# A change to a kernel

A Trainium2 kernel in raw Bass. Each change is traced through the code before it is run; then its result is given, and at the end why.

## The inputs

The reference program's inputs, by name, type and shape:

~~~text
x: float32 [4, 512, 256]
condB_theta: float32 [4]
condB_phi: float32 [4]
itok_B_34_63: int32 [4]
fside_Bx16xSxS_0: float32 [4, 16, 512, 512]
mask_Bx1xSxS_bk0: bool [4, 1, 512, 512]
L1_cond_W_ada: float32 [256, 512]
L1_cond_b_ada: float32 [512]
L1_cond_Wq: float32 [256, 256]
L1_cond_bq: float32 [256]
L1_cond_Wk: float32 [256, 256]
L1_cond_bk: float32 [256]
L1_cond_Wv: float32 [256, 256]
L1_cond_bv: float32 [256]
L1_cond_Wo: float32 [256, 256]
L1_cond_bo: float32 [256]
L1_cond_W1: float32 [256, 1024]
L1_cond_b1: float32 [1024]
L1_cond_W2: float32 [1024, 256]
L1_cond_b2: float32 [256]
L1_cond_g2: float32 [256]
L1_cond_beta2: float32 [256]
~~~

## The kernel

This version passes the check below. Parts that the changes do not touch are left out, as marked.

~~~python
from contextlib import ExitStack
import math
import numpy as np
import concourse.bass as bass
from concourse import mybir
F32 = mybir.dt.float32
BF16 = mybir.dt.bfloat16
I32 = mybir.dt.int32
U8 = mybir.dt.uint8
U32 = mybir.dt.uint32
ALU = mybir.AluOpType
ACT = mybir.ActivationFunctionType
B, S, D, H, DH, F = 4, 512, 256, 16, 16, 1024
P = 128
NT = S // P
TILES = B * NT
NC = D // P
NF = F // P
QUADS = H // 4
HALF = 2 * P
HALVES = 2 * QUADS
UNITS = 8 * HALVES
LOADS = UNITS // 4
RING = 4
NSB = 4
NSC = 8
LEAD = 3
VW = 32
ONE = DH
EPS = 1e-5
MASKED = -1e30
LOWEST = -3.0e38
INV_2PI = 1.0 / (2.0 * math.pi)
ROUND = 12582912.0
TWO_PI_A = 6.28125
TWO_PI_B = float(np.float32(np.round((2.0 * math.pi - TWO_PI_A) * 2**22) / 2**22))
TWO_PI_C = 2.0 * math.pi - TWO_PI_A - TWO_PI_B
PI_IN = 3.1415925
TERMS = [(0, 0), (0, 1), (1, 0), (1, 1), (0, 2), (2, 0)]
ROWS = len(TERMS) * DH
MOVES = 2
STORES = []
for term, (of_q, of_k) in enumerate(TERMS):
    STORES += [(of_q, term, 0, 4)] if of_q == of_k else [(of_q, term, 0, 2), (of_k, term, 2, 4)]
SIN_E, COS_E, COS_T, SIN_T, COS_P, SIN_P, ANGLES = 0, 4, 8, 12, 16, 20, 24
C_ID, C_FREQ, C_TURN, C_PHASE, C_ALL = 0, P, P + 1, P + 1 + 24, P + 1 + 48
SLICE_AT = [19, 26, 33, 40]
OUT_AT = [6, 14]
PV_AT, COPY_AT, CTX_TURN_AT, DENOM_AT, DIVIDE_AT = 5, 8, 11, 12, 12
V_COPY_AT = 9
ON_PE = 3
POOL_MASKS = 3 * HALVES
def constants():
    c = np.zeros((P, C_ALL), np.float32)
    c[:, C_ID:C_ID + P] = np.eye(P, dtype=np.float32)
    step = np.float32(-math.log(10000.0) / (P - 1))
    c[:, C_FREQ] = np.exp(np.arange(P, dtype=np.float32) * step)
    for at in (COS_E, COS_T, COS_P):
        c[:, C_TURN + at:C_TURN + at + 4] = 0.25
        c[:, C_PHASE + at:C_PHASE + at + 4] = math.pi / 2
    return c
def rotate_then_attend_then_feed_forward(nc, x, theta, phi, timestep, bias, mask, w_ada, b_ada, wq, bq, wk, bk,
                                         wv, bv, wo, bo, w1, b1, w2, b2, g2, beta2, const, out):
    ctx = ExitStack()
    with ctx:
        def sb(name, shape, dt=F32):
            return ctx.enter_context(nc.sbuf_tensor(name, shape, dt))
        def sem(name):
            return ctx.enter_context(nc.semaphore(name))
        term_rows = nc.dram_tensor("term_rows", (4, P, len(TERMS), S), BF16, kind="Internal").ap()
        bank_s = [ctx.enter_context(nc.psum_tensor(f"bank_s{i}", [P, S], F32)) for i in range(NSB)]
        bank_t = [ctx.enter_context(nc.psum_tensor(f"bank_t{i}", [P, S], F32)) for i in range(2)]
        bank_c = ctx.enter_context(nc.psum_tensor("bank_c", [P, S], F32))
        bank_m = ctx.enter_context(nc.psum_tensor("bank_m", [P, S], F32))
        pair = [bank_c, bank_m]
        bank_ctx = bank_c[:, 0:HALF]
        bank_ctx_t = bank_c[:, HALF:2 * HALF]
        ring = sb("ring", [P, RING, 2, 2, S])
        probs = sb("probs", [P, 2, 4, NT, HALF])
        scores = sb("scores", [P, NSC, S])
        stack_q = sb("stack_q", [ROWS, 2, 4, S], BF16)
        stack_k = sb("stack_k", [ROWS, 2, 4, S], BF16)
        parts = sb("parts", [P, 3, 4, S], BF16)
        qk_full = sb("qk_full", [P, 4, P])
        qk_rest = sb("qk_rest", [P, 4, P])
        x_now = sb("x_now", [P, 2, D])
        xT = sb("xT", [P, 2, NC, P])
        X = sb("X", [P, TILES, D])
        V = sb("V", [P, NT, H, VW])
        V_next = sb("V_next", [P, NT, H, DH])
        mask_add = sb("mask_add", [P, TILES, S], BF16)
        ctx_raw = sb("ctx_raw", [P, 2, HALF])
        ctx_sum = sb("ctx_sum", [P, 2, 4])
        ctx_tok = sb("ctx_tok", [P, NT, D])
        ctxT = sb("ctxT", [P, NC, S])
        cst = sb("cst", [P, C_ALL])
        w_qk = sb("w_qk", [P, NC, 2 * D])
        w_v = sb("w_v", [P, NC, D])
        w_o = sb("w_o", [P, NC, D])
        b_qk = sb("b_qk", [P, 4])
        bv_row = sb("bv_row", [P, D])
        bo_row = sb("bo_row", [P, D])
        b2_row = sb("b2_row", [P, D])
# ... lines 104 to 176 left out
        v_proj = sem("v_proj")
        v_out = sem("v_out")
        cast1 = sem("cast1")
        rest1 = sem("rest1")
# ... lines 181 to 198 left out
        wo_bias = sem("wo_bias")
        y_done = sem("y_done")
        h_done = sem("h_done")
        h_turned = sem("h_turned")
# ... lines 203 to 207 left out
        o_done = sem("o_done")
        FREE_S, FREE_SC, FREE_T, FREE_P, FREE_C, FREE_R, FREE_G, FREE_1 = NSB, NSC, 2, 2, 1, 2, 4, 1
        def unit(u):
            blk, j, q = u // 8, u % 8 // 2, u % 2
            return blk, j, 2 * (blk % 2) + q
        def block_at(u, after):
            return (u - after) // 8 - 1 if (u - after) % 8 == 0 else None
        def left_over(after):
            return [of for of in range(HALVES) if 8 * (of + 1) + after >= UNITS]
        def by_act(u):
            return u % 4 == 2
        def ff_bank(f):
            return (bank_t + bank_s[2:4])[f % 4]
        block = ctx.enter_context(nc.Block())
        @block.sync
        def _(sp):
            sp.dma_start(cst[:, :], const).then_inc(angles_in, 16)
            for src, at in ((timestep, None), (theta, COS_T), (theta, SIN_T), (phi, COS_P), (phi, SIN_P)):
                dst = t_int[:, :] if at is None else angle[:, at:at + B]
                sp.dma_start(dst, src.rearrange("(o b) -> o b", o=1).broadcast_to([P, B])).then_inc(angles_in, 16)
            sp.dma_start(x_raw[:, 0:NT, :], x[0].rearrange("(t p) d -> p t d", p=P)).then_inc(x_in[0], 16)
# ... lines 229 to 243 left out
            sp.dma_start(beta2_col[:, :], beta2).then_inc(rows_in, 16)
            def load_bias(b, c, first=False):
                if not first:
                    sp.wait_ge(summed, b * UNITS + 4 * (c - RING) + 4 + FREE_S)
                blk, h = c // 2, 4 * (c // 4) + 2 * (c % 2)
                q0 = HALF * (blk % 2)
                src = bias[b] if first else bias[bass.ds(b, 1)].rearrange("o h q k -> (o h) q k")
                for i in range(2):
                    sp.dma_start(ring[:, c % RING, i, :, :], src[h + i, q0:q0 + HALF, :].rearrange("(t p) k -> p t k", p=P))\
                        .then_inc(bias_in[c % RING], 16)
            def await_all(*pairs):
                pairs = [(s, n if isinstance(n, int) else sp.snap(n)) for s, n in pairs]
                for s, n in pairs:
                    sp.wait_ge(s, n)
            def store_parts(b, some):
                split = NT * (b + 1)
                if 0 in some:
                    before = [] if isinstance(b, int) and b == 0 else [(stacked[i], b * (2 * MOVES * 16)) for i in range(2)]
                    await_all((rest2, split), (cast2, split), *before)
                for i in some:
                    part, term, lo, hi = STORES[i]
                    sp.dma_start(term_rows[lo:hi, :, term, :].rearrange("m p n -> p m n"), parts[:, part, lo:hi, :]).then_inc(stored, 16)
            def stack(b, g, first=False):
                through = [] if first else [(qk_done, b * UNITS + 16 * (g - 1))]
                in_dram = [(stored, b * (16 * len(STORES)) + 16 * len(STORES))] if g == 0 else []
                await_all(*through, *in_dram)
                r = 64 * (g % 2)
                for dst, m in ((stack_q, g // 2), (stack_k, 2 + g // 2)):
                    sp.dma_start(dst[:, g % 2, :, :], term_rows[m, r:r + 64].rearrange("(h d) s n -> (d s) h n", h=4))\
                        .then_inc(stacked[g % 2], 16)
            for c in range(RING):
                load_bias(0, c, first=True)
            store_parts(0, range(len(STORES)))
            stack(0, 0, first=True)
            stack(0, 1, first=True)
            def batch(b, last):
                for c in range(RING, LOADS + RING):
                    if c < LOADS:
                        load_bias(b, c)
                    elif not last:
                        load_bias(b + 1, c - LOADS)
                    if c == 6:
                        stack(b, 2)
                    if c == 10:
                        stack(b, 3)
                    if not last:
                        if c == 15:
                            store_parts(b + 1, range(0, 5))
                        if c == 16:
                            store_parts(b + 1, range(5, len(STORES)))
                        if c == 17:
                            stack(b + 1, 0)
                if not last:
                    stack(b + 1, 1)
# ... lines 298 to 303 left out
            for b in range(B):
                for t in range(NT):
                    sp.wait_ge(o_done, NT * b + t + 1 + FREE_1)
                    sp.dma_start(out[b, P * t:P * t + P, :], o_sb[:, b % 2, t, :]).then_inc(out_in[b % 2], 16)
            for i in range(2):
                sp.wait_ge(out_in[i], 16 * TILES // 2)
        @block.gpsimd
        def _(pool):
            pool.memset(eps[:, :], EPS).then_inc(ready, 1)
            pool.memset(V[:, :, :, :], 0.0).then_inc(ready, 1)
            pool.wait_ge(ready, 2)
            pool.memset(V[:, :, :, ONE:ONE + 1], 1.0).then_inc(ready, 1)
            pool.wait_ge(angles_in, 16 * 6)
            pool.tensor_copy(ident_half[:, :], ident).then_inc(ready, 1)
            def mask_bias(b, c, h):
                if h == 0:
                    pool.wait_ge(bias_in[c % RING], (b * (LOADS // RING) + c // RING + 1) * 32)
                    pool.tensor_tensor(pool_spare[:, c % RING:c % RING + 1], eps[:, :], eps[:, :], ALU.add)
                q = 2 * (c // 2 % 2)
                src = ring[:, c % RING, h, :, :]
                pool.tensor_tensor(src, src, mask_add[:, bass.ds(b * NT + q, 2), :], ALU.add).then_inc(masked, 1)
            def first_rest(s, t):
                pool.wait_ge(qk_out, s + 1)
                pool.wait_ge(cast1, s + 1)
                pool.wait_ge(cast2, s)
                pool.wait_ge(rest2, s)
                pool.tensor_tensor(qk_rest[:, :, :], qk_full[:, :, :], parts[:, 0, :, P * t:P * t + P], ALU.subtract)\
                    .then_inc(rest1, 1)
            def second_rest(s, t):
                pool.wait_ge(rest1, s + 1)
                pool.wait_ge(cast2, s + 1)
                pool.tensor_tensor(parts[:, 2, :, P * t:P * t + P], qk_rest[:, :, :], parts[:, 1, :, P * t:P * t + P],
                                   ALU.subtract).then_inc(rest2, 1)
            def mask_load(b, c):
                for h in range(2):
                    if 2 * (c % 2) + h != ON_PE:
                        mask_bias(b, c, h)
            pool.wait_ge(mask_done, 1)
            for c in range(2):
                mask_load(0, c)
            for t in range(NT):
                first_rest(t, t)
                second_rest(t, t)
            pool.wait_ge(mask_done, 2)
            def batch(b, last):
                for c in range(2, LOADS + 2):
                    if c < LOADS:
                        mask_load(b, c)
                    elif not last:
                        mask_load(b + 1, c - LOADS)
                    for t, at in enumerate(SLICE_AT):
                        if not last:
                            if c == at // 4 + 2:
                                first_rest((b + 1) * NT + t, t)
                            if c == at // 4 + 3:
                                second_rest((b + 1) * NT + t, t)
            with pool.Fori(0, B - 1) as b:
                batch(b, False)
            batch(B - 1, True)
            pool.wait_ge(rows_in, 16 * 6)
            with pool.Fori(0, B) as b:
                pool.wait_ge(y_done, B * 2 + FREE_1)
                pool.wait_ge(o_done, b * NT + FREE_1)
                pool.tensor_tensor(yb, X[:, bass.ds(b * NT, NT), :],
                                   b2_row[:, :].rearrange("p (o d) -> p o d", o=1).broadcast_to([P, NT, D]),
                                   ALU.add).then_inc(yb_done, 1)
        @block.scalar
        def _(act):
            act.wait_ge(angle_step, 10)
            act.activation(sincos[:, :], angle[:, :], ACT.Sin).then_inc(sin_done, 1)
            act.wait_ge(sin_done, 1)
            act.activation(emb[:, :], sincos[:, SIN_E:COS_E + B], ACT.Silu).then_inc(silu_done, 1)
            def cosines(b):
                act.wait_ge(x_in[b], 16)
                for pair, at in ((0, COS_T), (2, COS_P)):
                    src, dst = (v[:, NT * b:NT * b + NT, :].rearrange("p t (n e) -> p (t n) e", e=4)[:, :, pair:pair + 2]
                                for v in (x_raw, X))
                    act.activation(dst, src, ACT.Copy, scale=sincos[:, at + b:at + b + 1]).then_inc(cos_part, 1)
            def deviations(lo, hi):
                act.wait_ge(aggr_done, hi)
                act.activation(sd[:, lo:hi], meanvar[:, lo:hi, 1], ACT.Sqrt, bias=eps[:, 0:1]).then_inc(sd_done, 1)
            def masks(lo, hi):
                act.activation(mask_add[:, lo:hi, :], mask_raw[:, lo:hi, :], ACT.Copy, scale=MASKED).then_inc(mask_done, 1)
            cosines(0)
            act.wait_ge(ready, 1)
            deviations(0, NT)
            act.wait_ge(proj_in, 16 * 6)
            act.activation(w_qk[:, :, 0:D], w_qk[:, :, 0:D], ACT.Copy, scale=DH ** -0.5).then_inc(wscaled, 1)
            act.activation(b_qk[:, 0:2], b_qk[:, 0:2], ACT.Copy, scale=DH ** -0.5).then_inc(wscaled, 1)
            def copy_x(s, t):
                if not isinstance(s, int) or s > 1:
                    act.wait_ge(x_turned, s - 1)
                src = X[:, bass.ds(s, 1), :].rearrange("p o d -> p (o d)")
                act.activation(x_now[:, t % 2, :], src, ACT.Copy).then_inc(x_copied, 1)
            def copy_xT(s, t, bank):
                act.wait_ge(x_turned, s + 1)
                if not isinstance(s, int) or s > 1:
                    act.wait_ge(v_proj, s - 1)
                act.activation(xT[:, t % 2, :, :], bank[:, 0:NC * P].rearrange("p (c n) -> p c n", c=NC), ACT.Copy)\
                    .then_inc(xT_out, 1)
            def cast_first(s, t, b, first=False):
                act.wait_ge(qk_out, s + 1)
                if t == 0 and not first:
                    act.wait_ge(stored, b * (16 * len(STORES)))
                act.activation(parts[:, 0, :, P * t:P * t + P], qk_full[:, :, :], ACT.Copy).then_inc(cast1, 1)
            def cast_second(s, t):
                act.wait_ge(rest1, s + 1)
                act.activation(parts[:, 1, :, P * t:P * t + P], qk_rest[:, :, :], ACT.Copy).then_inc(cast2, 1)
# ... lines 412 to 418 left out
            for t in range(NT):
                cast_first(t, t, 0, first=True)
                if t + 2 < NT:
                    copy_x(t + 2, t + 2)
                cast_second(t, t)
                if t + 2 < NT:
                    copy_xT(t + 2, t + 2, pair[t % 2])
            for b in range(1, B):
                cosines(b)
            deviations(NT, TILES)
            masks(NT, TILES)
            def shift_act(b, u):
                act.wait_ge(summed, b * UNITS + u + 1 + FREE_S)
                act.activation(scores[:, u % NSC, :], scores[:, u % NSC, :], ACT.Identity, scale=-1.0,
                               bias=row_max[:, u % NSC:u % NSC + 1]).then_inc(shifted_act, 1)
            def exp(b, u):
                blk, j, q = unit(u)
                if u % 8 == 0:
                    act.wait_ge(pv_done, b * HALVES + blk - 2 + 1 + FREE_P)
                act.wait_ge(turned, b * UNITS + u + 1 + FREE_SC)
                act.activation(probs[:, blk % 2, j, :, P * (q % 2):P * (q % 2) + P],
                               bank_t[u % 2][:, :].rearrange("p (k q) -> p k q", k=NT), ACT.Exp,
                               scale=-1.0 if by_act(u) else 1.0).then_inc(exped, 1)
            def copy_ctx(b, blk):
                act.wait_ge(pv_done, b * HALVES + blk + 1 + FREE_P)
                act.wait_ge(ctx_turned, b * HALVES + blk - 2 + 1 + FREE_R)
                act.activation(ctx_raw[:, blk % 2, :], bank_ctx, ACT.Copy).then_inc(ctx_out, 1)
            def copy_back(b, i):
                act.wait_ge(back_turned, b * 2 + i + 1 + FREE_1)
                act.wait_ge(wo_done, b * 2 + FREE_1)
                act.activation(ctxT[:, :, HALF * i:HALF * i + HALF],
                               bank_m[:, :].rearrange("p (c n) -> p c n", c=NC), ACT.Copy).then_inc(back_out, 1)
            def batch(b, first, last):
                for u in range(UNITS):
                    if u + 1 < UNITS and by_act(u + 1):
                        shift_act(b, u + 1)
                    exp(b, u)
                    of = block_at(u, COPY_AT)
                    if of is not None and of >= 0:
                        copy_ctx(b, of)
                    elif of is not None and not first:
                        copy_ctx(b - 1, HALVES + of)
                    if u == V_COPY_AT:
                        act.wait_ge(v_out, (b + 1) * NT)
                        act.wait_ge(ready, 3)
                        act.wait_ge(pv_done, b * HALVES + FREE_P)
                        act.activation(V[:, :, :, 0:DH], V_next[:, :, :, :], ACT.Copy).then_inc(v_moved, 1)
                    if not first and u in (OUT_AT[0], OUT_AT[1]):
                        copy_back(b - 1, OUT_AT.index(u))
                    if not last:
                        for t, at in enumerate(SLICE_AT):
                            s = (b + 1) * NT + t
                            if u == at - 4:
                                if t == 0 and first:
                                    act.wait_ge(normed, TILES)
                                copy_x(s, t)
                            if u == at - 1:
                                copy_xT(s, t, bank_m)
                            if u == at + 1:
                                cast_first(s, t, b + 1)
                            if u == at + 3:
                                cast_second(s, t)
            batch(0, True, False)
            with act.Fori(1, B - 1) as b:
                batch(b, False, False)
            batch(B - 1, False, True)
            for of in left_over(COPY_AT):
                copy_ctx(B - 1, of)
            copy_back(B - 1, 0)
            copy_back(B - 1, 1)
            act.wait_ge(aggr_done, 2 * TILES)
            act.activation(sd2[:, :], meanvar2[:, :, 1], ACT.Sqrt, bias=eps[:, 0:1]).then_inc(sd_done, 1)
            act.wait_ge(rows_in, 16 * 6)
            def copy_hT(b):
                for c in range(NC):
                    act.wait_ge(h_turned, b * NC + c + 1)
                    if c == 0:
                        act.wait_ge(ff1_done, b * NF)
                    act.activation(hT[:, c, :], bank_s[c][:, :], ACT.Identity, scale=g2_col[:, c:c + 1],
                                   bias=beta2_col[:, c:c + 1]).then_inc(hT_out, 1)
            def feed(b, last):
                for f in range(NF):
                    act.wait_ge(ff1_done, b * NF + f + 1)
                    if f == 0:
                        act.wait_ge(ff2_done, b * NT + FREE_1)
                    act.activation(gT[:, f, :], ff_bank(f)[:, :], ACT.Gelu_apprx_sigmoid, bias=b1_col[:, f:f + 1])\
                        .then_inc(gelu_done, 1)
                if not last:
                    copy_hT(b + 1)
            copy_hT(0)
            with act.Fori(0, B - 1) as b:
                feed(b, False)
            feed(B - 1, True)
        @block.tensor
        def _(pe):
            pe.wait_ge(wide_done, 1)
            pe.wait_ge(ada_in, 32)
            for b in range(B):
                for c in range(NC):
                    mm = pe.matmul(bank_s[b][:, :], emb_wide[:, c * B + b, :], w_ada_sb[:, c, :],
                                   start=(c == 0), stop=(c == NC - 1))
                mm.then_inc(emb_done, 1)
            def slice_turn(s, t, bank, y_before):
                pe.wait_ge(x_copied, s + 1)
                if y_before is None:
                    if s > 1:
                        pe.wait_ge(v_out, s - 1)
                else:
                    pe.wait_ge(v_out, s)
                    pe.wait_ge(y_done, y_before + FREE_1)
                for c in range(NC):
                    mm = pe.transpose(bank[:, P * c:P * c + P], x_now[:, t % 2, P * c:P * c + P], ident)
                mm.then_inc(x_turned, 1)
            def slice_qk(s, t, bank):
                pe.wait_ge(xT_out, s + 1)
                for m in range(4):
                    for c in range(NC):
                        mm = pe.matmul(bank[:, P * m:P * m + P], w_qk[:, c, P * m:P * m + P], xT[:, t % 2, c, :],
                                       start=(c == 0), stop=(c == NC - 1))
                mm.then_inc(qk_proj, 1)
            def slice_v(s, t, bank):
                pe.wait_ge(qk_out, s + 1)
                for c in range(NC):
                    mm = pe.matmul(bank[:, 0:D], xT[:, t % 2, c, :], w_v[:, c, :], start=(c == 0), stop=(c == NC - 1))
                mm.then_inc(v_proj, 1)
            pe.wait_ge(proj_in, 16 * 6)
            pe.wait_ge(wscaled, 2)
            slice_turn(0, 0, pair[0], None)
            slice_turn(1, 1, pair[1], None)
            slice_qk(0, 0, pair[0])
            for t in range(NT):
                if t + 1 < NT:
                    slice_qk(t + 1, t + 1, pair[1 - t % 2])
                slice_v(t, t, pair[t % 2])
                if t + 2 < NT:
                    slice_turn(t + 2, t + 2, pair[t % 2], None)
            pe.wait_ge(v_out, NT)
            pe.wait_ge(ready, 4)
            def qk(b, u):
                blk, j, q = unit(u)
                g = blk // 2
                pe.wait_ge(summed, b * UNITS + u - NSB + 1 + FREE_S)
                if u % 16 == 0:
                    pe.wait_ge(stacked[g % 2], (b * 2 + g // 2 + 1) * (MOVES * 16))
                mm = pe.matmul(bank_s[u % NSB][:, :], stack_q[:, g % 2, j, P * q:P * q + P], stack_k[:, g % 2, j, :],
                               start=True, stop=(j != ON_PE))
                if j == ON_PE:
                    at = b * NT + q
                    mask = mask_add[:, at, :] if isinstance(b, int) else mask_add[:, bass.ds(at, 1), :].rearrange("p o k -> p (o k)")
                    mm = pe.matmul(bank_s[u % NSB][:, :], ident_half[:, :], mask, start=False, stop=True)
                mm.then_inc(qk_done, 1)
            def turn(b, u):
                if by_act(u):
                    pe.wait_ge(shifted_act, b * (UNITS // 4) + u // 4 + 1)
                else:
                    pe.wait_ge(shifted, b * (UNITS - UNITS // 4) + u + 1 - (u + 1) // 4)
                pe.wait_ge(exped, b * UNITS + u - 2 + 1 + FREE_T)
                for k in range(NT):
                    mm = pe.transpose(bank_t[u % 2][:, P * k:P * k + P], scores[:, u % NSC, P * k:P * k + P], ident)
                mm.then_inc(turned, 1)
            def pv(b, blk, k):
                if k == 0:
                    pe.wait_ge(exped, b * UNITS + 8 * blk + 8 + FREE_T)
                    pe.wait_ge(ctx_norm, b * HALVES + blk + FREE_1)
                    pe.wait_ge(v_moved, b + 1)
                for j in range(4):
                    mm = pe.matmul(bank_ctx[VW * j:VW * j + VW, :], V[:, k, 4 * (blk // 2) + j, :],
                                   probs[:, blk % 2, j, k, :], start=(k == 0), stop=(k == NT - 1))
                if k == NT - 1:
                    mm.then_inc(pv_done, 1)
            def ctx_turn(b, blk):
                pe.wait_ge(ctx_out, b * HALVES + blk + 1 + FREE_C)
                for q in range(2):
                    mm = pe.transpose(bank_ctx_t[:, P * q:P * q + P], ctx_raw[:, blk % 2, P * q:P * q + P], ident)
                mm.then_inc(ctx_turned, 1)
            def back_turn(b, i):
                pe.wait_ge(ctx_norm, (b + 1) * HALVES - 1 + i + FREE_1)
                if i == 1:
                    pe.wait_ge(y_done, b * 2 + 1 + FREE_1)
                elif isinstance(b, int) and b == B - 1:
                    pe.wait_ge(v_out, B * NT)
                else:
                    pe.wait_ge(v_out, (b + 2) * NT)
                for c in range(NC):
                    for q in range(2):
                        mm = pe.transpose(bank_m[:, P * (2 * c + q):P * (2 * c + q) + P],
                                          ctx_tok[:, 2 * i + q, P * c:P * c + P], ident)
                mm.then_inc(back_turned, 1)
            def project_out(b, i):
                pe.wait_ge(back_out, b * 2 + i + 1)
                for q in range(2):
                    for c in range(NC):
                        at = P * (2 * i + q)
                        mm = pe.matmul(bank_m[:, D * q:D * q + D], ctxT[:, c, at:at + P], w_o[:, c, :],
                                       start=(c == 0), stop=(c == NC - 1))
                mm.then_inc(wo_done, 1)
            def batch(b, first, last):
                for u in range(UNITS):
                    blk, p = u // 8, u % 8
                    if u + LEAD < UNITS:
                        qk(b, u + LEAD)
                    elif not last:
                        qk(b + 1, u + LEAD - UNITS)
                    if u > 0:
                        turn(b, u - 1)
                    elif not first:
                        turn(b - 1, UNITS - 1)
                    of = block_at(u, CTX_TURN_AT)
                    if of is not None and of >= 0:
                        ctx_turn(b, of)
                    elif of is not None and not first:
                        ctx_turn(b - 1, HALVES + of)
                    for k in range(NT):
                        of = block_at(u, PV_AT + k)
                        if of is not None and of >= 0:
                            pv(b, of, k)
                        elif of is not None and not first:
                            pv(b - 1, HALVES + of, k)
                    for i, at in enumerate(OUT_AT):
                        if u == at and not first:
                            back_turn(b - 1, i)
                        if u == at + 2 and not first:
                            project_out(b - 1, i)
                    if not last:
                        for t, at in enumerate(SLICE_AT):
                            s = (b + 1) * NT + t
                            if u == at:
                                slice_turn(s, t, bank_m, b * 2)
                            if u == at + 1:
                                slice_qk(s, t, bank_m)
                            if u == at + 3:
                                slice_v(s, t, bank_m)
            pe.wait_ge(row_done, 2 * B)
            for u in range(LEAD):
                qk(0, u)
            batch(0, True, False)
            with pe.Fori(1, B - 1) as b:
                batch(b, False, False)
            batch(B - 1, False, True)
            turn(B - 1, UNITS - 1)
            for u in range(UNITS, UNITS + CTX_TURN_AT + 1):
                for what, at in [(ctx_turn, CTX_TURN_AT)] + [(pv, PV_AT + k) for k in range(NT)]:
                    of = block_at(u, at)
                    if of is not None and of < HALVES:
                        what(B - 1, of, *([at - PV_AT] if what is pv else []))
            back_turn(B - 1, 0)
            project_out(B - 1, 0)
            back_turn(B - 1, 1)
            project_out(B - 1, 1)
            def turn_h(b):
                for c in range(NC):
                    for t in range(NT):
                        if c == 0:
                            pe.wait_ge(h_done, b * NT + t + 1)
                        if t == 0:
                            pe.wait_ge(hT_out, b * NC)
                        mm = pe.transpose(bank_s[c][:, P * t:P * t + P], h_now[:, t, P * c:P * c + P], ident)
                    mm.then_inc(h_turned, 1)
            def feed(b, last):
                pe.wait_ge(hT_out, (b + 1) * NC)
                for f in range(NF):
                    pe.wait_ge(gelu_done, b * NF + f - 4 + 1 + FREE_G)
                    for c in range(NC):
                        mm = pe.matmul(ff_bank(f)[:, :], w1_sb[:, c, P * f:P * f + P], hT[:, c, :],
                                       start=(c == 0), stop=(c == NC - 1))
                    mm.then_inc(ff1_done, 1)
                if not last:
                    turn_h(b + 1)
                for t in range(NT):
                    if t >= 2:
                        pe.wait_ge(o_done, b * NT + t - 1 + FREE_1)
                    else:
                        pe.wait_ge(o_done, b * NT + FREE_1)
                    for f in range(NF):
                        if t == 0:
                            pe.wait_ge(gelu_done, b * NF + f + 1 + FREE_G)
                        mm = pe.matmul(pair[t % 2][:, 0:D], gT[:, f, P * t:P * t + P], w2_sb[:, f, :],
                                       start=(f == 0), stop=(f == NF - 1))
                    mm.then_inc(ff2_done, 1)
            turn_h(0)
            pe.wait_ge(ffn_in, 32)
            with pe.Fori(0, B - 1) as b:
                feed(b, False)
            feed(B - 1, True)
        @block.vector
        def _(dve):
            for s, n in ((summed, FREE_S), (turned, FREE_SC), (exped, FREE_T), (pv_done, FREE_P), (ctx_out, FREE_C),
                         (ctx_turned, FREE_R), (gelu_done, FREE_G), (ctx_norm, FREE_1), (y_done, FREE_1), (wo_done, FREE_1),
                         (back_turned, FREE_1), (ff2_done, FREE_1), (o_done, FREE_1)):
                dve.sem_inc(s, n)
            steps = [0]
            def step(ins):
                steps[0] += 1
                ins.then_inc(angle_step, 1)
                dve.wait_ge(angle_step, steps[0])
# ... lines 714 to 721 left out
            for part in (TWO_PI_A, TWO_PI_B, TWO_PI_C):
# ... lines 723 to 725 left out
                if part != TWO_PI_C:
                    step(ins)
                else:
                    ins.then_inc(minus_done, 1)
                    dve.wait_ge(minus_done, 1)
# ... lines 731 to 739 left out
            def sines(b):
                for i, (to, fro, s) in enumerate(((0, 1, sincos[:, SIN_T + b:SIN_T + b + 1]), (1, 0, minus[:, SIN_T + b:SIN_T + b + 1]),
                                                  (2, 3, sincos[:, SIN_P + b:SIN_P + b + 1]), (3, 2, minus[:, SIN_P + b:SIN_P + b + 1]))):
                    if i % 2 == 0:
                        dve.wait_ge(cos_part, 2 * b + i // 2 + 1)
                    src, dst = (v[:, NT * b:NT * b + NT, :].rearrange("p t (n e) -> p (t n) e", e=4) for v in (x_raw, X))
                    dve.scalar_tensor_tensor(out=dst[:, :, to], in0=src[:, :, fro], scalar=s, in1=dst[:, :, to],
                                             op0=ALU.mult, op1=ALU.add).then_inc(rotated, 1)
            def statistics(b):
                dve.wait_ge(rotated, 4 * b + 4)
                for i in range(NT * b, NT * b + NT):
                    dve.bn_stats(stats[:, i, :], X[:, i, :]).then_inc(stat_done, 1)
                for i in range(NT * b, NT * b + NT):
                    dve.wait_ge(stat_done, i + 1)
                    dve.bn_aggr(meanvar[:, i, :], stats[:, i, :]).then_inc(aggr_done, 1)
# ... lines 755 to 764 left out
            def reciprocals(lo, hi, n):
                dve.wait_ge(sd_done, n)
                dve.reciprocal(rstd[:, lo:hi], sd[:, lo:hi]).then_inc(rstd_done, 1)
                dve.wait_ge(rstd_done, n)
            reciprocals(0, NT, 1)
            dve.wait_ge(row_done, 2 * B)
            def norm_batch(b):
                for t in range(NT):
                    i = NT * b + t
                    dve.scalar_tensor_tensor(out=X[:, i, :], in0=X[:, i, :], scalar=meanvar[:, i, 0:1],
                                             in1=row_scale[:, b, 0:D], op0=ALU.subtract, op1=ALU.mult).then_inc(centred, 1)
                for t in range(NT):
                    i = NT * b + t
                    dve.wait_ge(centred, i + 1)
                    dve.scalar_tensor_tensor(out=X[:, i, :], in0=X[:, i, :], scalar=rstd[:, i:i + 1],
                                             in1=row_scale[:, b, D:2 * D], op0=ALU.mult, op1=ALU.add).then_inc(normed, 1)
            def qk_bias(s, bank):
                dve.wait_ge(qk_proj, s + 1)
                dve.wait_ge(rest1, s)
                dve.wait_ge(cast1, s)
                dve.tensor_tensor(qk_full[:, :, :], bank[:, :].rearrange("p (m n) -> p m n", m=4),
                                  b_qk[:, :].rearrange("p (m o) -> p m o", o=1).broadcast_to([P, 4, P]), ALU.add)\
                    .then_inc(qk_out, 1)
            def v_bias(s, t, b, bank):
                dve.wait_ge(v_proj, s + 1)
                if t == 0:
                    dve.wait_ge(v_moved, b)
                dve.tensor_tensor(V_next[:, t, :, :], bank[:, 0:D].rearrange("p (h w) -> p h w", h=H),
                                  bv_row[:, :].rearrange("p (h w) -> p h w", h=H), ALU.add).then_inc(v_out, 1)
            norm_batch(0)
            dve.wait_ge(wscaled, 2)
# ... lines 796 to 808 left out
            def await_sum(b, u):
                dve.wait_ge(qk_done, b * UNITS + u + 1)
                blk, j, q = unit(u)
                if j != ON_PE:
                    dve.wait_ge(masked, b * POOL_MASKS + 3 * blk + j + 1)
                dve.wait_ge(turned, b * UNITS + u - NSC + 1 + FREE_SC)
            def sum_max(b, u):
                c = u // 4
                dve.tensor_tensor_reduce(out=scores[:, u % NSC, :], in0=bank_s[u % NSB][:, :],
                                         in1=ring[:, c % RING, u % 4 // 2, u % 2, :], scale=1.0, scalar=LOWEST,
                                         op0=ALU.add, op1=ALU.max, accum_out=row_max[:, u % NSC:u % NSC + 1]).then_inc(summed, 1)
            def shift(b, u, last=False):
                if not by_act(u):
                    dve.wait_ge(summed, b * UNITS + u + 1 + FREE_S)
                if u + 2 < UNITS:
                    await_sum(b, u + 2)
                elif not last:
                    await_sum(b + 1, u + 2 - UNITS)
                if by_act(u):
                    dve.tensor_copy(dve_spare[:, 0:1], eps[:, :])
                else:
                    dve.tensor_scalar(scores[:, u % NSC, :], scores[:, u % NSC, :], row_max[:, u % NSC:u % NSC + 1], None,
                                      ALU.subtract).then_inc(shifted, 1)
            def denominator(b, blk):
                dve.wait_ge(ctx_turned, b * HALVES + blk + 1 + FREE_R)
                dve.reciprocal(ctx_sum[:, :, :], bank_ctx_t.rearrange("p (q h w) -> p q h w", q=2, h=4)[:, :, :, ONE])\
                    .then_inc(ctx_recip, 1)
            def divide(b, blk):
                dve.wait_ge(ctx_recip, b * HALVES + blk + 1)
                if blk == 0:
                    dve.wait_ge(back_turned, b * 2 + FREE_1)
                q0, g = 2 * (blk % 2), blk // 2
                for q in range(2):
                    src = bank_ctx_t[:, P * q:P * q + P].rearrange("p (h w) -> p h w", h=4)[:, :, 0:DH]
                    ins = dve.tensor_tensor(ctx_tok[:, q0 + q, 4 * DH * g:4 * DH * (g + 1)].rearrange("p (h w) -> p h w", h=4),
                                            src, ctx_sum[:, q, :].rearrange("p (h o) -> p h o", o=1).broadcast_to([P, 4, DH]),
                                            ALU.mult)
                ins.then_inc(ctx_norm, 1)
            def residual(b, i):
                src = bank_m[:, :].rearrange("p (q d) -> p q d", q=2)
                dst = X[:, bass.ds(b * NT + 2 * i, 2), :]
                dve.wait_ge(wo_done, b * 2 + i + 1 + FREE_1)
                dve.tensor_tensor(dst, src, dst, ALU.add).then_inc(wo_bias, 1)
                dve.wait_ge(wo_bias, b * 2 + i + 1)
                dve.tensor_tensor(dst, dst, bo_row[:, :].rearrange("p (o d) -> p o d", o=1).broadcast_to([P, 2, D]), ALU.add)\
                    .then_inc(y_done, 1)
            def residual_stats(b, i):
                dve.wait_ge(y_done, b * 2 + i + 1 + FREE_1)
                for q in range(2):
                    at = b * NT + 2 * i + q
                    dve.bn_stats(stats2[:, bass.ds(at, 1), :].rearrange("p o s -> p (o s)"),
                                 X[:, bass.ds(at, 1), :].rearrange("p o s -> p (o s)")).then_inc(stat_done, 1)
            def batch(b, first, last):
                for u in range(UNITS):
                    blk, p = u // 8, u % 8
                    if first and u < 2:
                        await_sum(b, u)
                    sum_max(b, u)
                    if u > 0:
                        shift(b, u - 1, last)
                    elif not first:
                        shift(b - 1, UNITS - 1)
                    for what, at in ((denominator, DENOM_AT), (divide, DIVIDE_AT)):
                        of = block_at(u, at)
                        if of is not None and of >= 0:
                            what(b, of)
                        elif of is not None and not first:
                            what(b - 1, HALVES + of)
                    for i, at in enumerate(OUT_AT):
                        if u == at + 3 and not first:
                            residual(b - 1, i)
                        if u == at + 4 and not first:
                            residual_stats(b - 1, i)
                    if not last:
                        for t, at in enumerate(SLICE_AT):
                            s = (b + 1) * NT + t
                            if u == at + 2:
                                qk_bias(s, bank_m)
                            if u == at + 4:
                                v_bias(s, t, b + 1, bank_m)
            batch(0, True, False)
            with dve.Fori(1, B - 1) as b:
                batch(b, False, False)
            batch(B - 1, False, True)
            shift(B - 1, UNITS - 1, True)
            for blk in left_over(DIVIDE_AT):
                denominator(B - 1, blk)
                divide(B - 1, blk)
            for i in range(2):
                residual(B - 1, i)
            for i in range(2):
                residual_stats(B - 1, i)
            for i in range(TILES):
                dve.wait_ge(stat_done, TILES + i + 1)
                dve.bn_aggr(meanvar2[:, i, :], stats2[:, i, :]).then_inc(aggr_done, 1)
            dve.wait_ge(sd_done, 3)
            dve.reciprocal(rstd2[:, :], sd2[:, :]).then_inc(rstd_done, 1)
            dve.wait_ge(rstd_done, 3)
            def normalise(b):
                dve.wait_ge(h_turned, b * NC)
                for t in range(NT):
                    at = b * NT + t
                    dve.tensor_scalar(h_now[:, t, :], X[:, bass.ds(at, 1), :].rearrange("p o d -> p (o d)"),
                                      meanvar2[:, bass.ds(at, 1), 0], rstd2[:, bass.ds(at, 1)],
                                      ALU.subtract, ALU.mult).then_inc(h_done, 1)
            def finish(b):
                dve.wait_ge(yb_done, b + 1)
                for t in range(NT):
                    dve.wait_ge(ff2_done, b * NT + t + 1 + FREE_1)
                    dve.tensor_tensor(o_sb[:, b % 2, t, :], pair[t % 2][:, 0:D], yb[:, t, :], ALU.add).then_inc(o_done, 1)
            normalise(0)
            for b in range(B):
                if b + 1 < B:
                    normalise(b + 1)
                if b >= 2:
                    dve.wait_ge(out_in[b % 2], 16 * NT * (b // 2))
                finish(b)
_INS = ["x", "condB_theta", "condB_phi", "itok_B_34_63", "fside_Bx16xSxS_0", "mask_Bx1xSxS_bk0",
        "L1_cond_W_ada", "L1_cond_b_ada", "L1_cond_Wq", "L1_cond_bq", "L1_cond_Wk", "L1_cond_bk",
        "L1_cond_Wv", "L1_cond_bv", "L1_cond_Wo", "L1_cond_bo", "L1_cond_W1", "L1_cond_b1",
        "L1_cond_W2", "L1_cond_b2", "L1_cond_g2", "L1_cond_beta2"]
_COLUMNS = ["bq", "bk", "b1", "g2", "beta2"]
def kernel(**inputs):
    import concourse.bacc as bacc
    from concourse.bass_utils import run_bass_kernel_spmd as run
    nc = bacc.Bacc("TRN2", target_bir_lowering=False, num_devices=1)
    arrays, args = {}, []
    for name in _INS + ["constants"]:
        a = np.ascontiguousarray(constants() if name == "constants" else inputs[name])
        if a.dtype == np.bool_:
            a = a.view(np.uint32)
# ... lines 940 to 942 left out
        args.append(nc.dram_tensor(f"in_{name}", a.shape, mybir.dt.from_np(a.dtype), kind="ExternalInput").ap())
    out = nc.dram_tensor("out", (B, S, D), F32, kind="ExternalOutput").ap()
# ... lines 945 to 948 left out
~~~

## The check

Each version is built for the chip and then run in the instruction-level simulator with its race detector on. The run must end, and the outputs must be finite and agree with the reference within bounds. A version can fail by a data race, a semaphore race, a deadlock, NaN or inf, wrong values, a read of memory that it has not written, or a refusal by the build. The simulator fills memory that was never written with NaN and refuses most reads of bytes that still belong to an earlier tile.

## Change 1, to the kernel above

~~~diff
--- before.py
+++ after.py
@@ -44,10 +44,12 @@
     STORES += [(of_q, term, 0, 4)] if of_q == of_k else [(of_q, term, 0, 2), (of_k, term, 2, 4)]
 SIN_E, COS_E, COS_T, SIN_T, COS_P, SIN_P, ANGLES = 0, 4, 8, 12, 16, 20, 24
 C_ID, C_FREQ, C_TURN, C_PHASE, C_ALL = 0, P, P + 1, P + 1 + 24, P + 1 + 48
-SLICE_AT = [19, 26, 33, 40]
-OUT_AT = [6, 14]
-PV_AT, COPY_AT, CTX_TURN_AT, DENOM_AT, DIVIDE_AT = 5, 8, 11, 12, 12
+SLICE_AT = [3, 22, 29, 36]
+OUT_AT = [11, 16]
+PV_AT, COPY_AT, CTX_TURN_AT, DENOM_AT, DIVIDE_AT = 6, 8, 11, 14, 14
 V_COPY_AT = 9
+SLICES_FIRST = sum(at < OUT_AT[0] for at in SLICE_AT)
+QK_BIAS_AT, CAST_AT, SLICE_V_AT, V_BIAS_AT, RESIDUAL_AT = 4, 3, 4, 7, 5
 ON_PE = 3
 POOL_MASKS = 3 * HALVES
 def constants():
@@ -353,9 +355,9 @@
                         mask_load(b + 1, c - LOADS)
                     for t, at in enumerate(SLICE_AT):
                         if not last:
-                            if c == at // 4 + 2:
+                            if c == at // 4 + 3:
                                 first_rest((b + 1) * NT + t, t)
-                            if c == at // 4 + 3:
+                            if c == at // 4 + 4:
                                 second_rest((b + 1) * NT + t, t)
             with pool.Fori(0, B - 1) as b:
                 batch(b, False)
@@ -468,15 +470,15 @@
                     if not last:
                         for t, at in enumerate(SLICE_AT):
                             s = (b + 1) * NT + t
-                            if u == at - 4:
+                            if u == at - 3:
                                 if t == 0 and first:
                                     act.wait_ge(normed, TILES)
                                 copy_x(s, t)
                             if u == at - 1:
                                 copy_xT(s, t, bank_m)
-                            if u == at + 1:
+                            if u == at + CAST_AT:
                                 cast_first(s, t, b + 1)
-                            if u == at + 3:
+                            if u == at + CAST_AT + 2:
                                 cast_second(s, t)
             batch(0, True, False)
             with act.Fori(1, B - 1) as b:
@@ -525,7 +527,8 @@
                         pe.wait_ge(v_out, s - 1)
                 else:
                     pe.wait_ge(v_out, s)
-                    pe.wait_ge(y_done, y_before + FREE_1)
+                    if t >= SLICES_FIRST:
+                        pe.wait_ge(y_done, y_before + FREE_1)
                 for c in range(NC):
                     mm = pe.transpose(bank[:, P * c:P * c + P], x_now[:, t % 2, P * c:P * c + P], ident)
                 mm.then_inc(x_turned, 1)
@@ -598,7 +601,7 @@
                 elif isinstance(b, int) and b == B - 1:
                     pe.wait_ge(v_out, B * NT)
                 else:
-                    pe.wait_ge(v_out, (b + 2) * NT)
+                    pe.wait_ge(v_out, (b + 2) * NT + (0 if isinstance(b, int) and b == B - 2 else SLICES_FIRST))
                 for c in range(NC):
                     for q in range(2):
                         mm = pe.transpose(bank_m[:, P * (2 * c + q):P * (2 * c + q) + P],
@@ -646,7 +649,7 @@
                                 slice_turn(s, t, bank_m, b * 2)
                             if u == at + 1:
                                 slice_qk(s, t, bank_m)
-                            if u == at + 3:
+                            if u == at + SLICE_V_AT:
                                 slice_v(s, t, bank_m)
             pe.wait_ge(row_done, 2 * B)
             for u in range(LEAD):
@@ -875,16 +878,16 @@
                         elif of is not None and not first:
                             what(b - 1, HALVES + of)
                     for i, at in enumerate(OUT_AT):
-                        if u == at + 3 and not first:
+                        if u == at + RESIDUAL_AT and not first:
                             residual(b - 1, i)
-                        if u == at + 4 and not first:
+                        if u == at + RESIDUAL_AT + 1 and not first:
                             residual_stats(b - 1, i)
                     if not last:
                         for t, at in enumerate(SLICE_AT):
                             s = (b + 1) * NT + t
-                            if u == at + 2:
+                            if u == at + QK_BIAS_AT:
                                 qk_bias(s, bank_m)
-                            if u == at + 4:
+                            if u == at + V_BIAS_AT:
                                 v_bias(s, t, b + 1, bank_m)
             batch(0, True, False)
             with dve.Fori(1, B - 1) as b:
~~~

### Trace

1. The diff, in order.
 - Schedule constants: `SLICE_AT` becomes 3, 22, 29, 36 and `OUT_AT` 11, 16. `PV_AT` is 6, `DENOM_AT` and `DIVIDE_AT` are 14. New offsets appear, and `SLICES_FIRST` is 1.
 - Pool: the two rests of a slice come one load `c` later relative to `at // 4` (`qk_rest`, `parts`, `rest1`, `rest2`).
 - ACT: `copy_x` moves to at-3, `cast_first` to at+3, `cast_second` to at+5.
 - PE `slice_turn`: slice 0 drops its `y_done` wait on `bank_m`.
 - PE `back_turn`: the `v_out` target gains 1, except for b == B-2.
 - PE `slice_v` moves to at+4.
 - DVE: residual to OUT+5, its statistics to OUT+6, `qk_bias` to at+4, `v_bias` to at+7.

2. Constants. UNITS = 64, HALVES = 8, NT = 4. Only 3 is below 11, so `SLICES_FIRST` = 1 holds as an integer. No new buffer or operand arises; the constants reposition existing instructions and targets, and `SLICES_FIRST` drops slice 0's `y_done` wait.

3. Does slice 0 overwrite `bank_m` under another user? In batch b, PE reaches `slice_turn(4(b+1), 0, bank_m, 2b)` at u = 3. It waits `v_out` >= 4(b+1), so slice 3 of the previous group has been read out. That slice's own turn, with t >= 1, waited for `y_done`, so the previous output projection was read out before it. For b = 0, `v_out` >= 4 covers the prologue slice 3 that used `pair[1]`, which is `bank_m`. The removed wait is covered by `pe.wait_ge(v_out, s)`.

4. Who takes `bank_m` next? `back_turn(b-1, 0)` at u = 11 waits `v_out` >= (b+1)·4 + 1.
 - b = 1: the target is 9, the count after slice 8, which is slice 0 of batch 2.
 - b = 2: the target is 13, after slice 12.
 - b = 3: the argument is the int 2 = B-2, so the target is 16 and no slice follows. With +1 the target would be 17, never reached; the conditional avoids that.
 - The tail `back_turn(3, 0)` waits 16.
 `back_turn(·, 1)` at u = 16 waits for the first residual's `y_done`. Slice 1 at u = 22 waits `y_done` >= 2b + 1, meaning both residuals of batch b-1. Every handover is held.

5. Inside a slice, `xT_out` orders the ACT read of `bank_m` before `slice_qk`, `qk_out` orders the DVE read before `slice_v`, and `v_out` orders the last read before the next turn. The Trainium skill's PSUM page makes any two engines in one bank and quadrant at once an error; these waits keep PE, ACT and DVE apart there.

6. Can `v_bias` for slice 0 overwrite `V_next` too early? It runs on DVE at u = 10, and the ACT copy that reads `V_next` is at u = 9. `dve.wait_ge(v_moved, b)` receives b+1, so it waits for this batch's copy. Does that loop? ACT 9 runs `shift_act(10)`, which needs sum 10, and `exp(9)`, which needs `turn(9)` on PE 10, which needs `shift(9)`. DVE 10 issues sum 10 and shift 9 before `v_bias`. The copy also needs `pv(b-1, 7)`, finished at PE 9. No cycle.

7. The pv chain for block n: pv on PE at 8n+14 to 8n+17, `copy_ctx` on ACT 8n+16, `ctx_turn` on PE 8n+19, divide on DVE 8n+22. ACT 8n+16 waits for PE 8n+17, whose `turn` needs only `exped` through 8n+14, so it does not need the blocked ACT item. `exp` at 8n+16 also waits `pv_done` of block n, from that same PE step, and is equally free. `pv(n+1)` at PE 8n+22 waits `ctx_norm` from DVE 8n+22; DVE there needs `turn` results and scores already issued. Because pv waits `ctx_norm`, it cannot write `bank_c` while DVE reads `bank_ctx_t`.

8. The batch boundary and tail. Block 6 pv is at u = 62 to 65, block 7 at 70 to 73, `ctx_turn(7)` at 75. The PE tail runs 64 to 75, so all are issued. `left_over(14)` gives [6, 7] and `left_over(8)` gives [6, 7]; the counts match.

9. The early slice in time. ACT 0 runs `copy_x`, PE 3 turns, ACT 2 waits for PE 3, PE 4 projects, DVE 7 adds bias, ACT 6 casts, PE 7 runs `slice_v`. PE 3 needs `ctx_turn(b-1, 6)`, whose `copy_ctx` is at ACT 0 and waits pv 6 at PE 1. ACT 2 blocks only on PE 3, whose `turn(2)` needs `exped` 0 and the shift issued at ACT 1. It advances.
 In batch 0, ACT 0 waits `normed` 16. The later `norm_batch` calls lie in left-out lines 796 to 808; no batch-loop line on DVE supplies them, so nothing printed turns this into a cycle.

10. Pool. For at = 3, `first_rest` is at c = 3, after masks for units up to 15, and needs DVE 7 and ACT 6. `second_rest` at c = 4 needs `cast2` from ACT 8, with masks through unit 19 present. For 22, 29, 36 the pairs are c = 8/9, 10/11, 12/13, needing bias additions at 26, 33, 40 with masks through 35, 43, 51. Every `second_rest` precedes the SP store at c = 15, so its wait can be met.

11. Does an early `cast_first` at ACT 6 write `parts` while SP still reads them? It waits `stored` >= (b+1)·160 with ten stores per batch, thus every store of batches 0 to b is complete. `cast_second` follows on the same queue, and Pool's `parts[2]` write follows `cast2`. `qk_full` and `qk_rest` keep their `rest1`, `cast1`, `cast2`, `rest2` waits. Closed by that `stored` wait.

12. Outputs. `back_turn(b-1, 0)` needs divide 6 (DVE 6); half 1 needs divide 7 (DVE 14, before PE 16). ACT 11 copies back, PE 13 projects, DVE 16 adds, PE 16 then turns half 1; DVE 16 needs only score 17 from PE 14. Half 1: ACT 16, PE 18, DVE 21, before slice 1 at PE 22. `divide(b, 0)` at DVE 22 waits `back_turned` >= 2b + 1, met from PE 16, so `ctx_tok` is not overwritten early.

13. Slices 2 and 3. PE 29 waits `v_out` of slice 1 from DVE 29, issued after `shift(28)`, the only item there that PE 29's `turn` needs. The pattern repeats at 36. `x_now` and `xT` keep two slots, guarded by `x_turned` and `v_proj`.

14. Forecast: the riskiest access is slice 0's write of `bank_m` without `y_done`; `pe.wait_ge(v_out, s)` before it and the raised `v_out` target in `back_turn` after it close it. No fault was found, the left-out lines being the residual doubt. The version should pass.

Verdict before the run: it passes the check (chance of passing: 90 in 100).

### Result

The version passed the check.

## Why change 1 passed

A near version deadlocked:

~~~text
DeadlockException: Deadlock detected!
simulate(): machine quiescent with 5 timeline(s) still parked — deadlock:
  Core 0: PE waits for ACT, ACT waits for PE.
  The program has branches, so an instruction said to be still to come may never run.
  Core 0: PE is stuck at I-1853 (EventSemaphore, just before kernel.py:531): x_copied (Sem137) is 4 and must be >= 5. ACT I-832 (Activation, kernel.py:398) would add 1, but comes 31 instructions after I-775, where ACT is stuck; 5 more instructions would add to it.
[cut]
~~~

From that version to this one:

~~~diff
--- before.py
+++ after.py
@@ -49,4 +49,5 @@
 PV_AT, COPY_AT, CTX_TURN_AT, DENOM_AT, DIVIDE_AT = 6, 8, 11, 14, 14
 V_COPY_AT = 9
+SLICES_FIRST = sum(at < OUT_AT[0] for at in SLICE_AT)
 QK_BIAS_AT, CAST_AT, SLICE_V_AT, V_BIAS_AT, RESIDUAL_AT = 4, 3, 4, 7, 5
 ON_PE = 3
@@ -470,5 +471,5 @@
                         for t, at in enumerate(SLICE_AT):
                             s = (b + 1) * NT + t
-                            if u == at - 4:
+                            if u == at - 3:
                                 if t == 0 and first:
                                     act.wait_ge(normed, TILES)
@@ -527,5 +528,6 @@
                 else:
                     pe.wait_ge(v_out, s)
-                    pe.wait_ge(y_done, y_before + FREE_1)
+                    if t >= SLICES_FIRST:
+                        pe.wait_ge(y_done, y_before + FREE_1)
                 for c in range(NC):
                     mm = pe.transpose(bank[:, P * c:P * c + P], x_now[:, t % 2, P * c:P * c + P], ident)
@@ -600,5 +602,5 @@
                     pe.wait_ge(v_out, B * NT)
                 else:
-                    pe.wait_ge(v_out, (b + 2) * NT)
+                    pe.wait_ge(v_out, (b + 2) * NT + (0 if isinstance(b, int) and b == B - 2 else SLICES_FIRST))
                 for c in range(NC):
                     for q in range(2):
~~~

The easiest break is the first copy of slice 0. With `SLICE_AT` starting at 3, `if u == at - 3:` gives u = 0, so ACT issues `copy_x(4, 0)` in batch 0 before PE reaches `slice_turn` at u = 3.

The near version kept `at - 4`, which is -1, a value that `range(UNITS)` never takes. Slice 0's copy was therefore never emitted. The four prologue copies leave `x_copied` at 4, and PE waits for 5, as the message says. ACT is likely parked in `copy_xT` at u = 2, on `x_turned` >= 5, which that PE turn would raise. The next copy belongs to slice 1, at u = 18, behind that wait. I-832 plus five more is six: three slices in each of two emitted batch bodies.

The dropped `y_done` wait matters next (not run). At b = 1 it would ask `y_done` >= 3, but PE issues the back turns at u = 11 and 16, after u = 3. `if t >= SLICES_FIRST:` skips it, while `pe.wait_ge(v_out, s)` still orders `bank_m`.

The deciding rule comes from the code, and the message confirms it: an engine's wait needs its increment to be emitted, and reachable, before the engines block.

On a chip. No chip run of this version is shown, and a pass in the simulator leaves that open.

The trace in hindsight. The forecast was right. Step 9 decided it with "ACT 0 runs `copy_x`", while steps 3 and 4 closed the `bank_m` handover. Step 14 ranked the `y_done` removal as the riskiest access; the run of the near version met the missing copy first.

Step 7, "needs only `exped` through 8n+14", is false: that `turn` of unit 8n+16 also waits `shifted`, from DVE 8n+17. Step 12, "DVE 16 needs only score 17 from PE 14", is false: it also needs the mask of unit 17, `turned` through unit 9, and `wo_done` from PE 13. None of these adds a cycle.

Step 9's `normed` doubt rested on left-out lines; the pass settles it for the checker.

To carry over. When a slice in an unrolled schedule is moved earlier, evaluate every relative offset for its first position: a negative result silently drops the instruction. Then check that each kept wait is met by work that is emitted and does not itself come behind that wait at its new position.
